# A change to a kernel

A Trainium2 kernel in raw Bass. Each change is traced through the code before it is run; then its result is given, and at the end why.

## The inputs

The reference program's inputs, by name, type and shape:

~~~text
L0_attn_x: float32 [16, 256, 128]
L0_attn_ddlerp_w: float32 [128, 128]
L0_attn_mix_r: float32 [128]
L0_attn_mix_k: float32 [128]
L0_attn_mix_v: float32 [128]
L0_attn_mix_g: float32 [128]
L0_attn_mix_w: float32 [128]
L0_attn_r_w: float32 [128, 128]
L0_attn_k_w: float32 [128, 128]
L0_attn_v_w: float32 [128, 128]
L0_attn_g_w: float32 [128, 128]
L0_attn_w_w: float32 [128, 128]
L0_attn_out_w: float32 [128, 128]
L0_attn_gn_weight: float32 [128]
L0_attn_gn_bias: float32 [128]
L0_ffn_w_gate: float32 [352, 128]
L0_ffn_w_up: float32 [352, 128]
L0_ffn_w_down: float32 [128, 352]
L0_c: float32 [16, 128]
L0_wmod: float32 [128, 768]
L1_attn_W_in: float32 [128, 512]
L1_attn_b_in: float32 [512]
L1_attn_conv_w: float32 [256, 1, 4]
L1_attn_conv_b: float32 [256]
L1_attn_W_bc: float32 [256, 512]
L1_attn_b_bc: float32 [512]
L1_attn_log_decay: float32 [256]
L1_attn_W_out: float32 [256, 128]
L1_attn_b_out: float32 [128]
L1_ffn_gate_w: float32 [128, 32]
L1_ffn_shared_gate_w: float32 [128, 256]
L1_ffn_shared_up_w: float32 [128, 256]
L1_ffn_shared_down_w: float32 [256, 128]
L1_ffn_routed_gate_w: float32 [32, 128, 256]
L1_ffn_routed_up_w: float32 [32, 128, 256]
L1_ffn_routed_down_w: float32 [32, 256, 128]
L1_c: float32 [16, 128]
L1_wmod: float32 [128, 768]
~~~

## The kernel

This version passes the check below. Parts that the changes do not touch are left out, as marked.

~~~python
from contextlib import ExitStack, contextmanager
import concourse.bass as bass
from concourse import mybir
F32 = mybir.dt.float32
I32 = mybir.dt.int32
U32 = mybir.dt.uint32
BF16 = mybir.dt.bfloat16
F32R = mybir.dt.float32r
ALU = mybir.AluOpType
ACT = mybir.ActivationFunctionType
AX = mybir.AxisListType
P = 128
B, T, D = 16, 256, 128
NTOK = B * T
BLK = 512
SEQS = BLK // T
TILES = BLK // P
NB = NTOK // BLK
# ... lines 19 to 26 left out
QBLK = 16
FF = 352
FFC = [(0, 128), (128, 128), (256, 96)]
ROUND = 1.5 * 2.0 ** 22
EXPONENT = 0x7F800000
SIXTH = float.fromhex("0x1.555558p-3")
DI = 256
CONV = 4
E = 32
FI = 256
NSLOT = NTILE + E
SA, CA, GA, SB_, CB, GB = range(6)
MAGIC = 2.0 ** 23
def blocks(eng, body, n=NB):
    with eng.Fori(0, n // 2 - 1) as i:
        for u in (0, 1):
            body(i * 2 + u, u, i, True)
# ... lines 44 to 56 stand in the diff
    load(1, 1)
    with sp.Fori(0, n // 2 - 1) as i:
        for u in (0, 1):
            used(i * 2 + u)
            load(i * 2 + (u + 2), u)
def blk(j):
    return bass.ds(j * BLK, BLK)
# ... lines 64 to 66 left out
    def sem(name):
        taken.append(nc.alloc_semaphore(name=prefix + name))
        return taken[-1]
# ... lines 70 to 72 left out
class Chain:
    def __init__(self, eng, sem):
        self.eng, self.sem, self.n = eng, sem, 0
    def link(self, ins):
        ins.then_inc(self.sem, 1)
        self.n += 1
        self.eng.wait_ge(self.sem, self.n)
def seqs(ap):
    return ap.rearrange("p (s t) -> p s t", s=SEQS)
class Norm:
    def __init__(self, nc, sb, sem, name, bank, mod, shift, scale, source_tokens):
# ... lines 84 to 100 left out
    def setup_pool(self, pool):
        pool.memset(self.half[:], -0.5).then_inc(self.s_half, 1)
        pool.wait_ge(self.s_half, 1)
    def setup_act(self, act):
        act.sem_inc(self.s_h, 1)
    def dve_stats(self, dve, j, u):
        for k in range(TILES):
            last = dve.bn_stats(self.stats[:, u, k, :], self.tokens(u, k))
        last.then_inc(self.s_stats, 1)
        dve.wait_ge(self.s_stats, j + 1)
        dve.sem_inc(self.s_seen, 1)
        for k in range(TILES):
            last = dve.bn_aggr(self.mv[:, u, k, :], self.stats[:, u, k, :])
        last.then_inc(self.s_mean, 1)
        dve.wait_ge(self.s_mean, j + 1)
        dve.tensor_scalar(self.ve[:, u, :], self.mv[:, u, :, 1], LN_EPS, None, ALU.add).then_inc(self.s_ve, 1)
    def pool_rstd(self, pool, j, u):
        pool.wait_ge(self.s_ve, j + 1)
        pool.tensor_tensor(self.rstd[:, u, :], self.ve[:, u, :], self.half[:], ALU.pow).then_inc(self.s_rstd, 1)
    def dve_normalise(self, dve, j, u):
        dve.wait_ge(self.s_rstd, j + 1)
        for k in range(TILES):
            last = dve.tensor_scalar(self.xhat[:, u, k * P:(k + 1) * P], self.tokens(u, k),
                                     self.mv[:, u, k, 0:1], self.rstd[:, u, k:k + 1],
                                     ALU.subtract, ALU.mult)
        last.then_inc(self.s_xhat, 1)
    def pe_turn(self, pe, ident, j, u):
        pe.wait_ge(self.s_xhat, j + 1)
        pe.wait_ge(self.s_h, j + 1)
        for k in range(TILES):
            last = pe.transpose(self.bank[:, k * P:(k + 1) * P], self.xhat[:, u, k * P:(k + 1) * P], ident[:])
        last.then_inc(self.s_turned, 1)
    def act_modulate(self, act, j, u, out):
        act.wait_ge(self.s_turned, j + 1)
        for s in range(SEQS):
            col = j * SEQS + s
            last = act.activation(out(s), self.bank[:, s * T:(s + 1) * T], ACT.Identity,
                                  bias=self.mod[:, self.shift, bass.ds(col, 1)],
                                  scale=self.mod[:, self.scale, bass.ds(col, 1)])
# ... lines 140 to 164 stand in the diff
def setup(nc, a, k, bank, empty, sorted_rows):
    with ExitStack() as ctx:
        sb = lambda n, s, dt=F32: ctx.enter_context(nc.sbuf_tensor("s0_" + n, s, dt))
        sem = ctx.enter_context(phase_semaphores(nc, "s0_"))
        raw = sb("raw", [P, 7, P])
        NQ = 6 * P + FF
        ffraw = sb("ffraw", [P, NQ])
        ffq = sb("ffq", [P, NQ])
        qt = quant_buffers(sb, "q", NQ)
# ... lines 174 to 185 left out
        s_clear, s_pool, s_dve, s_ident = sem("ffn_cleared"), sem("pool_steps"), sem("dve_steps"), sem("ident_made")
        s_silu, s_condp, s_condT, s_modp = sem("silu_cond"), sem("cond_turned"), sem("condT_ready"), sem("mod_ready")
        s_rawp, s_ffq, s_ffp, s_act = sem("raw_turned"), sem("ffn_quantised"), sem("ffn_turned"), sem("act_steps")
        s_const, s_adec = sem("constants_made"), sem("decay_ready")
        with nc.Block() as block:
            @block.sync
            def _(sp):
# ... lines 193 to 197 left out
                for m, name in enumerate(("gate", "up")):
# ... lines 199 to 202 left out
                    sp.dma_start(ffraw[0:FF - 2 * P, o + 2 * P:o + 3 * P], w[2 * P:FF, :]).then_inc(s_ff, 16)
                sp.dma_start(ffraw[:, 6 * P:NQ], a["L0_ffn_w_down"]).then_inc(s_ff, 16)
# ... lines 205 to 209 left out
            def _(pool):
# ... lines 211 to 221 left out
                c.link(pool.affine_select(out=k["before"][:], in_=k["before"][:], compare_op=ALU.is_gt, fill=0.0,
                                          base=0, pattern=[[1, P]], channel_multiplier=-1))
# ... lines 224 to 227 left out
                pool.wait_ge(s_dve, 1)
# ... lines 229 to 231 left out
            def _(act):
# ... lines 233 to 238 left out
                with nc.allow_non_contiguous_dma(reason="vectors of one value per partition"):
                    for dst, src in loads:
                        act.dma_start(dst, src).then_inc(s_vec, 16)
# ... lines 242 to 252 left out
                act.activation(k["w0"][:, 0:4, :], bank[0][:].rearrange("p (m e) -> p m e", e=P), ACT.Copy)
                act.activation(k["w0"][:, 4:7, :], bank[1][:, 0:3 * P].rearrange("p (m e) -> p m e", e=P), ACT.Copy)
                act.wait_ge(s_ffp, 9)
                act.activation(k["gu0"][:, 0:FF], bank[4][:, 0:FF], ACT.Copy)
                act.activation(k["gu0"][:, FF:2 * FF], bank[5][:, 0:FF], ACT.Copy)
                act.activation(k["d0"][:, 0:2, :], bank[6][:, 0:2 * P].rearrange("p (m e) -> p m e", e=P), ACT.Copy)
                act.activation(k["d0"][0:96, 2, :], bank[6][0:96, 2 * P:3 * P], ACT.Copy)
# ... lines 260 to 262 left out
                act.wait_ge(s_zero, 16)
            @block.vector
            def _(dve):
                c = Chain(dve, s_dve)
                dve.memset(ffraw[:], 0.0).then_inc(s_clear, 1)
                c.link(dve.memset(empty, 0.0))
# ... lines 269 to 276 stand in the diff
                    c.link(dve.tensor_copy(mod[:], bank[3][:, layer * 6 * B:(layer + 1) * 6 * B].rearrange("p (m b) -> p m b", m=6)))
                    for n, (scale, gate) in enumerate(((CA, GA), (CB, GB))):
                        c.link(dve.tensor_scalar(mod[:, scale, :], mod[:, scale, :], 1.0, None, ALU.add))
                        c.link(dve.scalar_tensor_tensor(out=mag[:, layer, n, :], in0=mod[:, gate, :], scalar=-1.0,
                                                        in1=mod[:, gate, :], op0=ALU.mult, op1=ALU.max))
                        c.link(dve.tensor_scalar(mag[:, layer, n, :], mag[:, layer, n, :], 0.25, None, ALU.max))
                        c.link(dve.tensor_scalar(mod[:, gate, :], mod[:, gate, :], 0.0, 2.0, ALU.is_ge, ALU.mult))
                        c.link(dve.scalar_tensor_tensor(out=mod[:, gate, :], in0=mod[:, gate, :], scalar=-1.0,
                                                        in1=mag[:, layer, n, :], op0=ALU.add, op1=ALU.mult))
                dve.wait_ge(s_ident, 1)
                dve.wait_ge(s_const, 1)
                c.link(dve.tensor_reduce(e8[:], k["ident"][:].rearrange("p (h v) -> p v h", v=DH), AX.X, ALU.add))
# ... lines 289 to 291 left out
                c.link(dve.tensor_tensor(k["centre"][:], k["ident"][:], k["mean"][:], ALU.subtract))
# ... lines 293 to 305 left out
            def _(pe):
                pe.wait_ge(s_ident, 1)
                pe.wait_ge(s_silu, 1)
                pe.transpose(bank[2][:, 0:2 * B], conds[:], k["ident"][0:2 * B, 0:2 * B]).then_inc(s_condp, 1)
# ... lines 310 to 317 left out
                for m in range(7):
                    pe.transpose(bank[m // 4][:, (m % 4) * P:(m % 4 + 1) * P], raw[:, m, :], k["ident"][:]).then_inc(s_rawp, 1)
                pe.wait_ge(s_ffq, 1)
                for m in range(2):
                    for n, (o, w) in enumerate(FFC):
                        pe.transpose(bank[4 + m][:, o:o + w], ffq[0:w, (3 * m + n) * P:(3 * m + n + 1) * P],
                                     k["ident"][0:w, 0:w]).then_inc(s_ffp, 1)
                for n, (o, w) in enumerate(FFC):
                    pe.transpose(bank[6][0:w, n * P:(n + 1) * P], ffq[:, 6 * P + o:6 * P + o + w], k["ident"][:]).then_inc(s_ffp, 1)
def attention0_in(nc, a, k, bank, out):
# ... lines 328 to 330 left out
    with ExitStack() as ctx:
        sb = lambda n, s, dt=F32: ctx.enter_context(nc.sbuf_tensor("s1_" + n, s, dt))
        sem = ctx.enter_context(phase_semaphores(nc, "s1_"))
        x = sb("x", [P, 2, TILES, D])
        hp = sb("hp", [P, 2, SEQS, T + 1])
        th, dd, diff, pp, qq, d2, sg, sw = (sb(n, [P, BLK]) for n in ("th", "dd", "diff", "pp", "qq", "d2", "sg", "sw"))
        mixed = sb("mixed", [P, n5, BLK])
        decay0 = sb("decay0", [P, 1])
        norm = Norm(nc, sb, sem, "n", bank[0], k["mod"][0], SA, CA, lambda u, t: x[:, u, t, :])
        s_x = [sem("x_loaded0"), sem("x_loaded1")]
        s_pad, s_ddp, s_tanh, s_dd = sem("pads_zeroed"), sem("ddlerp_product"), sem("tanh_ready"), sem("dd_ready")
        s_diff, s_p, s_q, s_d2, s_mix = (sem(n) for n in ("diff_ready", "pp_ready", "qq_ready", "d2_ready", "mix_ready"))
# ... lines 343 to 346 left out
        before = lambda u: hp[:, u, :, 0:T]
        bias = k["vec"]
        with nc.Block() as block:
            @block.sync
            def _(sp):
                load_pairs(sp, lambda j, u: sp.dma_start(x[:, u], xv[:, bass.ds(j * TILES, TILES), :]).then_inc(s_x[u], 16),
                           lambda j: sp.wait_ge(norm.s_xhat, j + 1))
            @block.gpsimd
            def _(pool):
                pool.sem_inc(s_dec, 1)
# ... lines 357 to 359 left out
                def body(j, u, i, more):
                    if more:
                        norm.pool_rstd(pool, j + 1, 1 - u)
                    pool.wait_ge(s_p, j + 1)
                    pool.tensor_tensor(seqs(qq[:]), before(u), seqs(pp[:]), ALU.add).then_inc(s_q, 1)
                    pool.wait_ge(s_sw, j + 1)
                    pool.tensor_tensor(out[WW][:, blk(j)], sw[:], decay0[:].to_broadcast([P, BLK]), ALU.mult).then_inc(s_dec, 1)
                blocks(pool, body)
                pool.wait_ge(s_dec, NB + 1)
                pool.memset(out[WW][:].rearrange("p (b t) -> p b t", b=B)[:, :, 0:1], 0.0)
            @block.vector
            def _(dve):
                dve.memset(hp[:, :, :, 0:1], 0.0).then_inc(s_pad, 1)
                dve.sem_inc(s_gate, 1)
# ... lines 374 to 377 left out
                def body(j, u, i, more):
                    norm.h_ready(dve, j)
                    dve.tensor_tensor(seqs(diff[:]), now(u), before(u), ALU.subtract).then_inc(s_diff, 1)
# ... lines 381 to 389 left out
                    dve.tensor_tensor(d2[:], diff[:], pp[:], ALU.subtract).then_inc(s_d2, 1)
                    dve.wait_ge(s_d2, j + 1)
                    dve.wait_ge(s_q, j + 1)
                    for n, (what, _) in enumerate(order):
                        col = (0, 1, 2, 3, 4)[what]
                        dve.scalar_tensor_tensor(out=mixed[:, n, :], in0=d2[:], scalar=bias[:, col:col + 1], in1=qq[:],
                                                 op0=ALU.mult, op1=ALU.add).then_inc(s_mix, 1)
# ... lines 397 to 444 left out
def attention0_out(nc, a, k, bank, inp, X):
    RR, KK, VV, GG, WW = range(5)
    with ExitStack() as ctx:
        sb = lambda n, s, dt=F32: ctx.enter_context(nc.sbuf_tensor("s2_" + n, s, dt))
        sem = ctx.enter_context(phase_semaphores(nc, "s2_"))
# ... lines 450 to 467 left out
        with nc.Block() as block:
# ... lines 469 to 473 left out
            def _(pool):
# ... lines 475 to 491 left out
                def main(j, u, i, more, behind):
                    if more:
                        lower_parts(j + 1, 1 - u)
                    add_pair(j, 0)
                    if behind:
                        newton(j - 1)
                    for q in range(1, NPAIR):
                        add_pair(j, q)
# ... lines 500 to 502 left out
            def _(pe):
# ... lines 504 to 537 left out
                def main(j, u, i, more, behind):
# ... lines 539 to 569 left out
            def _(dve):
                dve.sem_inc(s_kv, 2)
                dve.sem_inc(s_st, 2)
                dve.sem_inc(s_prod, 2)
                dve.sem_inc(s_pair, NPAIR)
                dve.sem_inc(s_t1, 2)
                dve.sem_inc(s_X, 1)
# ... lines 577 to 600 left out
                def tail_gate(j):
                    dve.wait_ge(s_t1, j + 3)
                    dve.scalar_tensor_tensor(out=y[:], in0=t1[:], scalar=k["vec"][:, 6:7], in1=inp[GG][:, blk(j)],
                                             op0=ALU.add, op1=ALU.mult).then_inc(s_y, 1)
# ... lines 605 to 613 left out
                def main(j, u, i, more, behind):
# ... lines 615 to 642 left out
            def _(act):
                act.sem_inc(s_xT, 1)
                act.sem_inc(s_rstd, 1)
                act.preload_act_table_set("natural_log_exp_and_others")
                act.wait_ge(s_eps, 1)
                def tail(j, u, i):
# ... lines 649 to 662 left out
                    act.activation(xT[:], bank[XB][:], ACT.Copy).then_inc(s_xT, 1)
                blocks(act, lambda j, u, i, more: tail(j, u, i))
class BlockNorm:
    def __init__(self, nc, sb, sem, k, X, turned, bank, mod, shift, scale):
        self.k, self.X, self.turned = k, X, turned
        self.xs = sb("xs", [P, 2, BLK])
        self.s_x = [sem("x_copied0"), sem("x_copied1")]
        self.s_xt = sem("x_turned")
        self.norm = Norm(nc, sb, sem, "n", bank, mod, shift, scale, lambda u, t: turned[:, t * P:(t + 1) * P])
    def sp_copies(self, sp):
        load_pairs(sp, lambda j, u: sp.dma_start(self.xs[:, u, :], self.X[:, blk(j)]).then_inc(self.s_x[u], 16),
                   lambda j: sp.wait_ge(self.s_xt, j + 1))
    def pe_turn_x(self, pe, j, u, i):
        pe.wait_ge(self.s_x[u], (i + 1) * 16)
        for t in range(TILES):
            last = pe.transpose(self.turned[:, t * P:(t + 1) * P], self.xs[:, u, t * P:(t + 1) * P], self.k["ident"][:])
        last.then_inc(self.s_xt, 1)
    def dve_stats(self, dve, j, u):
        dve.wait_ge(self.s_xt, j + 1)
        self.norm.dve_stats(dve, j, u)
    def pool(self, pool):
        self.norm.setup_pool(pool)
        self.norm.pool_rstd(pool, 0, 0)
        blocks(pool, lambda j, u, i, more: self.norm.pool_rstd(pool, j + 1, 1 - u) if more else None)
def mlp0(nc, a, k, bank, X, experts):
    with ExitStack() as ctx:
        sb = lambda n, s, dt=F32: ctx.enter_context(nc.sbuf_tensor("s3_" + n, s, dt))
# ... lines 690 to 713 stand in the diff
                    norm.h_ready(pe, j)
                    pe.wait_ge(s_hqT, j + 1)
                    for t in range(nt):
                        last = pe.transpose(H[:, t * P:(t + 1) * P], h[:, t * P:(t + 1) * P], k["ident"][:])
                    last.then_inc(s_ht, 1)
                def turn_hq(j):
                    pe.wait_ge(s_hq, j + 1)
                    for t in range(nt):
                        last = pe.transpose(H[:, t * P:(t + 1) * P], hq[:, t * P:(t + 1) * P], k["ident"][:])
                    last.then_inc(s_hqt, 1)
                def gate_up(j):
                    pe.wait_ge(s_hqT, j + 2)
                    pe.wait_ge(s_hidT, j * 3 + 3)
                    for t in range(nt):
                        pe.wait_ge(s_hid, j * nt + t + 1)
# ... lines 729 to 782 stand in the diff
                        last = dve.scalar_tensor_tensor(out=xb, in0=DOWN[:, s * T:(s + 1) * T],
# ... lines 784 to 790 stand in the diff
                    act.dma_start(experts[:, :, o:o + w], a[f"L1_ffn_routed_{name}_w"].rearrange("e p i -> p e i")).then_inc(s_w, 16)
                for c in range(2):
                    act.dma_start(experts[:, :, 2 * FI + c * D:2 * FI + (c + 1) * D],
# ... lines 794 to 821 stand in the diff
        sb = lambda n, s, dt=F32: ctx.enter_context(nc.sbuf_tensor("s4_" + n, s, dt))
        sem = ctx.enter_context(phase_semaphores(nc, "s4_"))
        bn = BlockNorm(nc, sb, sem, k, X, bank[0], bank[1], k["mod"][1], SA, CA)
        norm = bn.norm
        h = sb("h", [P, BLK])
        pad = CONV - 1
        ups = sb("ups", [P, 2, SEQS, pad + T])
        th = sb("th", [P, 2, 2, BLK])
        cv, us, bs, st, yc = (sb(n, [P, 2, BLK]) for n in ("cv", "us", "bs", "st", "yc"))
        r = sb("r", [P, BLK])
        s_pad, s_in, s_u, s_th, s_cv, s_conv, s_us = (sem(n) for n in (
            "pads_zeroed", "in_product", "u_ready", "gate_ready", "conv_steps", "conv_done", "us_ready"))
        s_bc, s_b, s_st, s_yc, s_y, s_out, s_r, s_X = (sem(n) for n in (
            "bc_product", "b_ready", "state_ready", "yc_ready", "y_ready", "out_product", "r_ready", "residual_done"))
        B_, C_, U_, G_, OUT = (bank[6], bank[7]), (bank[2], bank[3]), (bank[4], bank[5]), (bank[6], bank[7]), bank[2]
        with nc.Block() as block:
# ... lines 838 to 844 left out
            def _(pe):
# ... lines 846 to 862 left out
                def w_out(j):
# ... lines 864 to 866 left out
                    mm.then_inc(s_out, 1)
# ... lines 868 to 870 left out
                def body(j, u, i, more):
                    if more:
                        bn.pe_turn_x(pe, j + 1, 1 - u, i + u)
                    w_bc(j)
                    if more:
                        norm.pe_turn(pe, k["ident"], j + 1, 1 - u)
                        pe.wait_ge(s_b, j * 2 + 2)
                        w_in(j + 1)
                    w_out(j)
                blocks(pe, body)
            @block.vector
            def _(dve):
                dve.memset(ups[:, :, :, 0:pad], 0.0).then_inc(s_pad, 1)
                dve.sem_inc(s_conv, 1)
                def conv(j):
                    for c in range(2):
                        dve.wait_ge(s_u, j * 2 + c + 3)
                        cc = seqs(cv[:, c, :])
                        for n in range(CONV):
                            src = ups[:, c, :, pad - n:pad - n + T]
                            w = k["conv_w"][:, c, pad - n:pad - n + 1]
                            if n == 0:
                                ins = dve.tensor_scalar(cc, src, w, None, ALU.mult)
                            else:
                                dve.wait_ge(s_cv, j * (2 * pad) + (c * pad + n))
                                ins = dve.scalar_tensor_tensor(out=cc, in0=src, scalar=w, in1=cc, op0=ALU.mult, op1=ALU.add)
                            if n < pad:
                                ins.then_inc(s_cv, 1)
                            else:
                                ins.then_inc(s_conv, 1)
# ... lines 901 to 903 left out
                def body(j, u, i, more):
                    if more:
                        bn.dve_stats(dve, j + 1, 1 - u)
                    for c in range(2):
                        dve.wait_ge(s_b, j * 2 + c + 1)
                        dve.tensor_tensor_scan(st[:, c, :], k["decay1"][:, c, :], bs[:, c, :], 0.0, ALU.mult, ALU.add).then_inc(s_st, 1)
                    if more:
                        norm.dve_normalise(dve, j + 1, 1 - u)
                    for c in range(2):
                        dve.wait_ge(s_st, j * 2 + c + 1)
                        dve.wait_ge(s_bc, j * 4 + c + 3)
                        dve.scalar_tensor_tensor(out=yc[:, c, :], in0=C_[c][:], scalar=k["b_bc"][:, 2 + c:3 + c], in1=st[:, c, :],
                                                 op0=ALU.add, op1=ALU.mult).then_inc(s_yc, 1)
                    for c in range(2):
                        dve.wait_ge(s_yc, j * 2 + c + 1)
                        dve.scalar_tensor_tensor(out=yc[:, c, :], in0=th[:, u, c, :], scalar=1.0, in1=yc[:, c, :],
                                                 op0=ALU.add, op1=ALU.mult).then_inc(s_y, 1)
# ... lines 921 to 923 left out
                    dve.tensor_tensor(X[:, blk(j)], r[:], X[:, blk(j)], ALU.add).then_inc(s_X, 1)
                blocks(dve, body)
            @block.scalar
            def _(act):
                norm.setup_act(act)
                act.sem_inc(s_u, 2)
                act.sem_inc(s_th, 2)
                act.sem_inc(s_r, 1)
# ... lines 932 to 942 left out
                def silu(j):
                    for c in range(2):
                        act.wait_ge(s_conv, j * 2 + c + 2)
                        act.activation(us[:, c, :], cv[:, c, :], ACT.Silu, bias=k["conv_b"][:, c:c + 1]).then_inc(s_us, 1)
# ... lines 947 to 963 left out
def experts_in(nc, k, bank, X, logits, rows, xtok):
    with ExitStack() as ctx:
        sb = lambda n, s, dt=F32: ctx.enter_context(nc.sbuf_tensor("s5_" + n, s, dt))
        sem = ctx.enter_context(phase_semaphores(nc, "s5_"))
        bn = BlockNorm(nc, sb, sem, k, X, bank[0], bank[1], k["mod"][1], SB_, CB)
        norm = bn.norm
        h = sb("h", [P, 2, BLK])
        mx, tmx, score = (sb(n, [P, TILES]) for n in ("mx", "tmx", "score"))
        s_ht, s_lg, s_mx, s_lc, s_tmx, s_score, s_rows, s_xk, s_hk = (sem(n) for n in (
            "h_turned", "logit_product", "max_ready", "logits_kept", "tanh_ready", "score_ready", "rows_ready",
            "x_kept", "h_kept"))
        H, LG = bank[2:4], bank[4]
        with nc.Block() as block:
# ... lines 977 to 985 left out
                def body(j, u, i, more):
                    if more:
                        norm.pool_rstd(pool, j + 1, 1 - u)
                    pool.wait_ge(norm.s_h, j + 2)
                    pool.tensor_copy(X[:, blk(j)], h[:, u, :]).then_inc(s_hk, 1)
# ... lines 991 to 1008 left out
                def body(j, u, i, more):
                    if more:
                        turn_x(j + 1, 1 - u, i + u)
                    heads(j, u)
                    if more:
                        norm.pe_turn(pe, k["ident"], j + 1, 1 - u)
# ... lines 1015 to 1034 left out
            def _(act):
# ... lines 1036 to 1044 left out
                def modulate(j, u):
                    norm.act_modulate(act, j, u, lambda s: h[:, u, s * T:(s + 1) * T])
# ... lines 1047 to 1062 left out
def route(nc, k, bank, X, xtok, gate, logits, rows, slot, tile_expert, sorted_rows):
    n = NTILE * E
    with ExitStack() as ctx:
        sb = lambda m, s, dt=F32: ctx.enter_context(nc.sbuf_tensor("s6_" + m, s, dt))
        sem = ctx.enter_context(phase_semaphores(nc, "s6_"))
# ... lines 1068 to 1072 left out
        nt, end, start = sb("nt", [P, E]), sb("end", [P, E]), sb("start", [P, E])
        te = sb("te", [1, NSLOT])
        diag = sb("diag", [P, 4, D])
        sg, hid = sb("sg", [P, 2, BLK]), sb("hid", [P, 2, 2, BLK])
        past = hid[0:1].rearrange("p u m (s e) -> p (u m s) e", e=E)
        s_dve, s_hot, s_pe, s_slot, s_sc = (sem(m) for m in ("dve_steps", "hot_ready", "counted", "slots_ready", "scattered"))
        s_diag, s_gp, s_gate = (sem(m) for m in ("diagonals_ready", "gate_product", "gate_ready"))
        s_sh, s_sg, s_hid, s_down, s_scaled, s_sum = (sem(m) for m in (
# ... lines 1081 to 1086 left out
        with nc.Block() as block:
            @block.vector
            def _(dve):
# ... lines 1090 to 1098 left out
                c.link(dve.tensor_copy(beforeb[:], k["before"][:]))
# ... lines 1100 to 1117 left out
                def hidden(j, u):
                    for m in range(2):
                        dve.wait_ge(s_sg, j * 2 + m + 1)
                        dve.tensor_tensor(hid[:, u, m, :], GU[2 * m + 1][:], sg[:, m, :], ALU.mult).then_inc(s_hid, 1)
                hidden(0, 0)
                dve.wait_ge(s_gate, B // 4)
                def body(j, u, i, more):
                    if more:
                        hidden(j + 1, 1 - u)
                    dve.wait_ge(s_down, j + 1)
                    g = gate[:, bass.ds(j * SEQS, SEQS), :].unsqueeze(2).to_broadcast([P, SEQS, TILES // SEQS, D])
                    d4 = DN[u][:].rearrange("p (s t d) -> p s t d", s=SEQS, d=D)
                    s4 = diag[:].rearrange("p (s t) d -> p s t d", s=SEQS)
                    dve.wait_ge(s_sum, j + 1)
                    dve.tensor_tensor(s4, d4, g, ALU.mult).then_inc(s_scaled, 1)
                    dve.wait_ge(s_scaled, j + 3)
                    dve.tensor_tensor(xtok[:, blk(j)], xtok[:, blk(j)], diag[:].rearrange("p c d -> p (c d)"), ALU.add).then_inc(s_sum, 1)
# ... lines 1135 to 1141 left out
            def _(pe):
# ... lines 1143 to 1152 left out
                def gate_up(j):
                    for m in range(2):
                        pe.wait_ge(s_hid, j * 2 + m + 1)
                        for part in range(2):
                            o = part * FI + m * P
                            mm = pe.matmul(GU[2 * m + part][:], k["sh_gu"][:, o:o + P], X[:, blk(j)], start=True, stop=True)
                        mm.then_inc(s_sh, 1)
                gate_up(0)
                pe.wait_ge(s_slot, 1)
                def body(j, u, i, more):
                    if more:
                        gate_up(j + 1)
                    pe.wait_ge(s_hid, j * 2 + 4)
                    pe.wait_ge(s_scaled, j + 1)
                    for t in range(TILES):
                        for m in range(2):
                            mm = pe.matmul(DN[u][:, t * D:(t + 1) * D], hid[:, u, m, t * P:(t + 1) * P], k["sh_d"][:, m, :],
                                           start=(m == 0), stop=(m == 1))
                    mm.then_inc(s_down, 1)
# ... lines 1172 to 1178 left out
                def body(j, u, i, more):
                    for m in range(2):
                        act.wait_ge(s_sh, j * 2 + m + 1)
                        act.wait_ge(s_hid, j * 2 + m + 1)
                        act.activation(sg[:, m, :], GU[2 * m][:], ACT.Silu).then_inc(s_sg, 1)
# ... lines 1184 to 1190 left out
                    pool.tensor_tensor(diag[:], k["ident"][:].unsqueeze(1).to_broadcast([P, 4, D]),
                                       k["mod"][1][:, GB, q * 4:(q + 1) * 4].unsqueeze(2).to_broadcast([P, 4, D]), ALU.mult)\
# ... lines 1193 to 1198 left out
def experts_run(nc, k, bank, experts, tile_expert, sorted_rows, routed_rows):
    ew = 2 * FI + 2 * D
    GROUP, BODY, RING = 4, 8, 4
    with ExitStack() as ctx:
        sb = lambda m, s, dt=F32: ctx.enter_context(nc.sbuf_tensor("s7_" + m, s, dt))
        sem = ctx.enter_context(phase_semaphores(nc, "s7_"))
# ... lines 1205 to 1207 left out
        sg, hid, hT = (sb(m, [P, 2, FI]) for m in ("sg", "hid", "hT"))
        s_x = [sem("x_loaded0"), sem("x_loaded1")]
        s_sc = [sem(f"scattered{r}") for r in range(RING)]
        s_xt, s_xT, s_gu, s_sg, s_hid, s_ht, s_hT, s_dn, s_ok, s_tok, s_go, s_turned = (sem(m) for m in (
# ... lines 1212 to 1214 left out
        def tiles(eng, step):
# ... lines 1216 to 1224 left out
        with nc.Block() as block:
# ... lines 1226 to 1235 left out
            def _(pe):
# ... lines 1237 to 1242 left out
                def gate_up(n, u, e):
                    pe.wait_ge(s_xT, n + 3)
                    pe.wait_ge(s_hid, n + 1)
                    pe.matmul(GU[u][:], xT[:, u, :], experts[:, bass.ds(e * ew, 2 * FI)], start=True, stop=True).then_inc(s_gu, 1)
# ... lines 1247 to 1252 left out
                def down(n, u, e):
                    pe.wait_ge(s_hT, n + 3)
                    pe.wait_ge(s_ok, n + 1)
                    for c in range(2):
                        mm = pe.matmul(DN[u][:, 0:D], hT[:, u, c * P:(c + 1) * P], experts[:, bass.ds(e * ew + (2 * FI + c * D), D)],
                                       start=(c == 0), stop=(c == 1))
                    mm.then_inc(s_dn, 1)
                experts_of = {}
                def step(n, s, q):
# ... lines 1262 to 1274 left out
            def _(act):
# ... lines 1276 to 1281 left out
                def silu(n, u):
                    act.wait_ge(s_gu, n + 1)
                    act.wait_ge(s_hid, n + 1)
                    act.activation(sg[:, u, :], GU[u][:, 0:FI], ACT.Silu).then_inc(s_sg, 1)
# ... lines 1286 to 1290 left out
                def step(n, s, q):
                    if inside(n, s, 1):
                        keep_x(n + 1, (s + 1) % 2)
                    if inside(n, s, -3):
                        keep_o(n - 3, (s - 3) % BODY, q + (s - 3) // BODY)
                    if inside(n, s, 0):
                        silu(n, s % 2)
# ... lines 1298 to 1300 left out
            def _(dve):
# ... lines 1302 to 1310 left out
                def step(n, s, q):
                    if inside(n, s, 0) and s % GROUP == 0:
                        keep_tokens(n, s, q)
                    if inside(n, s, -2):
                        dve.wait_ge(s_ht, n - 1)
                        dve.tensor_copy(hT[:, s % 2, :], HT[s % 2][:, 0:FI]).then_inc(s_hT, 1)
                    if inside(n, s, 0):
                        dve.wait_ge(s_sg, n + 1)
                        dve.tensor_tensor(hid[:, s % 2, :], GU[s % 2][:, FI:2 * FI], sg[:, s % 2, :], ALU.mult).then_inc(s_hid, 1)
# ... lines 1320 to 1331 left out
def finish(nc, xtok, gate, routed_rows, out):
    with ExitStack() as ctx:
        sb = lambda m, s, dt=F32: ctx.enter_context(nc.sbuf_tensor("s8_" + m, s, dt))
        sem = ctx.enter_context(phase_semaphores(nc, "s8_"))
# ... lines 1336 to 1340 left out
        tiles = lambda x: x.rearrange("p (t d) -> p t d", d=D)
# ... lines 1342 to 1349 left out
                def body(j, u, i, more):
                    g = gate[:, bass.ds(j * SEQS, SEQS), :].unsqueeze(2).to_broadcast([P, SEQS, TILES // SEQS, D])
                    four = lambda x: x.rearrange("p (s t d) -> p s t d", s=SEQS, d=D)
                    dve.wait_ge(s_y[u], i * 16 + 16)
                    dve.wait_ge(s_st[u], i * 16 + 16)
                    dve.tensor_tensor(four(o[:, u, :]), four(y[:, u, :]), g, ALU.mult).then_inc(s_ys, 1)
                    dve.wait_ge(s_ys, j + 1)
                    dve.tensor_tensor(o[:, u, :], o[:, u, :], xtok[:, blk(j)], ALU.add).then_inc(s_o, 1)
# ... lines 1358 to 1362 left out
                def body(j, u, i, more):
                    act.wait_ge(s_o, j + 1)
                    act.dma_start(ov[:, bass.ds(j * TILES, TILES), :], tiles(o[:, u, :])).then_inc(s_st[u], 16)
# ... lines 1366 to 1368 left out
def program(nc, a, out, sorted_rows, routed_rows):
    with ExitStack() as ctx:
        def sb(name, shape, dt=F32):
            return ctx.enter_context(nc.sbuf_tensor(name, shape, dt))
        bank = [ctx.enter_context(nc.psum_tensor(f"bank{i}", [P, 512], F32)) for i in range(8)]
        k = {
            "ident": sb("ident", [P, P]), "before": sb("before", [P, P]), "ones": sb("ones", [P, P]),
# ... lines 1376 to 1382 left out
        X = sb("X", [P, NTOK])
# ... lines 1384 to 1428 left out
~~~

## The check

Each version is built for the chip and then run in the instruction-level simulator with its race detector on. The run must end, and the outputs must be finite and agree with the reference within bounds. A version can fail by a data race, a semaphore race, a deadlock, NaN or inf, wrong values, a read of memory that it has not written, or a refusal by the build. The simulator fills memory that was never written with NaN and refuses most reads of bytes that still belong to an earlier tile. The race detector takes semaphore waits and drains, with what follows from them, as order. Queue order serves between TensorE's matmuls and transposes, except in the row-tile case below; on another engine it does not order a compute instruction's write after an earlier compute instruction's read, whatever the distance. It also counts as data races, when nothing orders them, two engines on one PSUM bank and 32-partition quadrant, reads included; two matmuls from different row tiles of one tiling mode into one bank and quadrant; and two Pool instructions in which different Q7 cores both read or both write the same 16 partitions, the cores being counted from each operand's start partition. A wait on an engine's compute instruction covers its earlier compute instructions. Most reads of SBUF or PSUM bytes last written under another tensor's name are refused, padding included.

## Change 1, to the kernel above

~~~diff
--- before.py
+++ after.py
@@ -44,13 +44,13 @@
     body(n - 2, 0, n // 2 - 1, True)
     body(n - 1, 1, n // 2 - 1, False)
 def lagged(eng, main, tail):
-    main(0, 0, 0, True, 0)
-    main(1, 1, 0, True, 1)
+    main(0, 0, 0, 2, 0)
+    main(1, 1, 0, 2, 1)
     with eng.Fori(0, NB // 2 - 2) as i:
-        main(i * 2 + 2, 0, i + 1, True, 2)
-        main(i * 2 + 3, 1, i + 1, True, 2)
-    main(NB - 2, 0, NB // 2 - 1, True, 2)
-    main(NB - 1, 1, NB // 2 - 1, False, 2)
+        main(i * 2 + 2, 0, i + 1, 2, 2)
+        main(i * 2 + 3, 1, i + 1, 2, 2)
+    main(NB - 2, 0, NB // 2 - 1, 1, 2)
+    main(NB - 1, 1, NB // 2 - 1, 0, 2)
     tail(NB - 1, 1, NB // 2 - 1)
 def load_pairs(sp, load, used, n=NB):
     load(0, 0)
@@ -140,25 +140,43 @@
         last.then_inc(self.s_h, 1)
     def h_ready(self, eng, j):
         eng.wait_ge(self.s_h, j + 2)
-def quantise(dve, chain_sem, base, src, out, n, tmp, s_out):
-    nb = n // QBLK
-    am, sc, inv = tmp["am"][:, 0:nb], tmp["sc"][:, 0:nb], tmp["inv"][:, 0:nb]
-    xn, ex = tmp["xn"][:, 0:n], tmp["ex"][:, 0:n]
-    b3 = lambda a: a.rearrange("p (b k) -> p b k", k=QBLK)
-    over = lambda a: a.unsqueeze(2).to_broadcast([P, nb, QBLK])
-    def step(k, ins):
-        ins.then_inc(chain_sem, 1)
-        dve.wait_ge(chain_sem, base + k)
-    step(1, dve.tensor_reduce(am, b3(src), AX.X, ALU.max, apply_absolute_value=True))
-    step(2, dve.tensor_scalar(sc, am, SIXTH, 1e-12, ALU.mult, ALU.max))
-    step(3, dve.reciprocal(inv, sc))
-    step(4, dve.tensor_tensor(b3(xn), b3(src), over(inv), ALU.mult))
-    step(5, dve.tensor_scalar(ex.bitcast(I32), xn.bitcast(I32), EXPONENT, None, ALU.bitwise_and))
-    step(6, dve.tensor_scalar(ex, ex, 1.0, ROUND, ALU.max, ALU.mult))
-    step(7, dve.tensor_tensor(xn, xn, ex, ALU.add))
-    step(8, dve.tensor_tensor(xn, xn, ex, ALU.subtract))
-    dve.tensor_tensor(b3(out), b3(xn), over(sc), ALU.mult).then_inc(s_out, 1)
-QSTEPS = 8
+class Quantise:
+    SCALES, SPACING, ROUNDED, ALL = 1, 1, 2, 7
+    def __init__(self, tmp, n, out):
+        nb = n // QBLK
+        self.am, self.sc, self.inv = tmp["am"][:, 0:nb], tmp["sc"][:, 0:nb], tmp["inv"][:, 0:nb]
+        self.xn, self.ex, self.out = tmp["xn"][:, 0:n], tmp["ex"][:, 0:n], out
+        self.by_block = lambda a: a.rearrange("p (b k) -> p b k", k=QBLK)
+        self.over = lambda a: a.unsqueeze(2).to_broadcast([P, nb, QBLK])
+    def largest(self, dve, src, s_done, start=0, width=None):
+        width = width or src.shape[-1]
+        am = self.am[:, start // QBLK:(start + width) // QBLK]
+        dve.tensor_reduce(am, self.by_block(src), AX.X, ALU.max, apply_absolute_value=True).then_inc(s_done, 1)
+    def scales(self, dve, chain, base, s_done):
+        dve.tensor_scalar(self.sc, self.am, SIXTH, 1e-12, ALU.mult, ALU.max).then_inc(chain, 1)
+        dve.wait_ge(chain, base + 1)
+        dve.reciprocal(self.inv, self.sc).then_inc(s_done, 1)
+    def divide(self, eng, src, s_done):
+        eng.tensor_tensor(self.by_block(self.xn), self.by_block(src), self.over(self.inv), ALU.mult).then_inc(s_done, 1)
+    def spacing(self, dve, chain, base, s_done):
+        dve.tensor_scalar(self.ex.bitcast(I32), self.xn.bitcast(I32), EXPONENT, None, ALU.bitwise_and).then_inc(chain, 1)
+        dve.wait_ge(chain, base + 1)
+        dve.tensor_scalar(self.ex, self.ex, 1.0, ROUND, ALU.max, ALU.mult).then_inc(s_done, 1)
+    def rounded(self, eng, chain, base, s_done, between=None):
+        eng.tensor_tensor(self.xn, self.xn, self.ex, ALU.add).then_inc(chain, 1)
+        if between is not None:
+            between()
+        eng.wait_ge(chain, base + 1)
+        eng.tensor_tensor(self.xn, self.xn, self.ex, ALU.subtract).then_inc(chain, 1)
+        eng.wait_ge(chain, base + 2)
+        eng.tensor_tensor(self.by_block(self.out), self.by_block(self.xn), self.over(self.sc), ALU.mult).then_inc(s_done, 1)
+    def behind_scales(self, dve, src, chain, base, s_done, between=None):
+        dve.wait_ge(chain, base + 2)
+        self.divide(dve, src, chain)
+        dve.wait_ge(chain, base + 3)
+        self.spacing(dve, chain, base + 3, chain)
+        dve.wait_ge(chain, base + 5)
+        self.rounded(dve, chain, base + 5, s_done, between)
 def quant_buffers(sb, name, n):
     return {"am": sb(name + "_am", [P, n // QBLK]), "sc": sb(name + "_sc", [P, n // QBLK]),
             "inv": sb(name + "_inv", [P, n // QBLK]), "xn": sb(name + "_xn", [P, n]), "ex": sb(name + "_ex", [P, n])}
@@ -269,8 +287,13 @@
                 dve.wait_ge(s_condp, 1)
                 dve.tensor_copy(condT[:], bank[2][:, 0:2 * B]).then_inc(s_condT, 1)
                 dve.wait_ge(s_ff, 16 * 5)
-                quantise(dve, s_dve, c.n, ffraw[:], ffq[:], NQ, qt, s_ffq)
-                c.n += QSTEPS
+                q = Quantise(qt, NQ, ffq[:])
+                q.largest(dve, ffraw[:], s_dve)
+                c.n += 1
+                dve.wait_ge(s_dve, c.n)
+                q.scales(dve, s_dve, c.n, s_dve)
+                q.behind_scales(dve, ffraw[:], s_dve, c.n, s_ffq)
+                c.n += q.ALL
                 dve.wait_ge(s_modp, 12)
                 for layer in range(2):
                     mod = k["mod"][layer]
@@ -690,24 +713,43 @@
         sem = ctx.enter_context(phase_semaphores(nc, "s3_"))
         bn = BlockNorm(nc, sb, sem, k, X, bank[0], bank[1], k["mod"][0], SB_, CB)
         norm = bn.norm
-        h, hq, hqT = (sb(n, [P, BLK]) for n in ("h", "hq", "hqT"))
+        h, ht, hq, hqT = (sb(n, [P, BLK]) for n in ("h", "ht", "hq", "hqT"))
         sg = sb("sg", [P, 2, FF])
         hid, hidq = sb("hid", [P, TILES * FF]), sb("hidq", [P, TILES * FF])
         hidT = sb("hidT", [P, 3, BLK])
-        qt = quant_buffers(sb, "q", TILES * FF)
+        quant_h = Quantise(quant_buffers(sb, "qh", BLK), BLK, hq[:])
+        quant_hid = Quantise(quant_buffers(sb, "q", TILES * FF), TILES * FF, hidq[:])
         s_w = sem("experts_loaded")
-        s_ht, s_q, s_hq, s_hqt, s_hqT = (sem(n) for n in ("h_turned", "quant_steps", "h_quantised", "hq_turned", "hqT_ready"))
-        s_gu, s_sg, s_hid, s_hidq = (sem(n) for n in ("gate_up", "silu_ready", "hidden_ready", "hidden_quantised"))
+        s_ht, s_htok, s_hmax, s_hscale, s_hdiv, s_hspace, s_hsteps, s_hround, s_hq, s_hqt, s_hqT = (sem(n) for n in (
+            "h_turned", "turned_h_kept", "h_largest", "h_scales_ready", "h_divided", "h_spacing_ready", "h_steps", "h_rounding", "h_quantised", "hq_turned",
+            "hqT_ready"))
+        s_gu, s_sg, s_hid, s_max, s_steps, s_hidq = (sem(n) for n in (
+            "gate_up", "silu_ready", "hidden_ready", "hidden_largest", "quant_steps", "hidden_quantised"))
         s_hidt, s_hidT, s_down, s_X = (sem(n) for n in ("hidden_turned", "hiddenT_ready", "down_product", "residual_done"))
         H, G, U, TURN, DOWN = bank[2], (bank[3], bank[4]), (bank[5], bank[6]), (bank[3], bank[4], bank[5]), bank[7]
         nt = TILES
+        hsteps = Quantise.SCALES + Quantise.SPACING
         with nc.Block() as block:
             @block.sync
             def _(sp):
                 bn.sp_copies(sp)
             @block.gpsimd
             def _(pool):
-                bn.pool(pool)
+                norm.setup_pool(pool)
+                def values(j):
+                    pool.wait_ge(s_hscale, j + 1)
+                    quant_h.divide(pool, ht[:], s_hdiv)
+                    pool.wait_ge(s_hspace, j + 1)
+                    quant_h.rounded(pool, s_hround, j * Quantise.ROUNDED, s_hq)
+                norm.pool_rstd(pool, 0, 0)
+                norm.pool_rstd(pool, 1, 1)
+                values(0)
+                def main(j, u, i, more, behind):
+                    if more == 2:
+                        norm.pool_rstd(pool, j + 2, u)
+                    if more:
+                        values(j + 1)
+                lagged(pool, main, lambda j, u, i: None)
             @block.tensor
             def _(pe):
                 def turn_h(j):
@@ -729,54 +771,61 @@
                         x = hqT[:, t * P:(t + 1) * P]
                         pe.matmul(G[t % 2][:, 0:FF], x, k["gu0"][:, 0:FF], start=True, stop=True)
                         pe.matmul(U[t % 2][:, 0:FF], x, k["gu0"][:, FF:2 * FF], start=True, stop=True).then_inc(s_gu, 1)
-                def down(j):
+                def down(j, tiles):
                     pe.wait_ge(s_hidq, j + 1)
+                    pe.wait_ge(s_hid, tiles)
                     for c, (o, w) in enumerate(FFC):
                         for t in range(nt):
                             last = pe.transpose(TURN[c][0:w, t * P:(t + 1) * P], hidq[:, t * FF + o:t * FF + o + w], k["ident"][:])
                         last.then_inc(s_hidt, 1)
                     pe.wait_ge(s_X, j + 1)
                     for c, (o, w) in enumerate(FFC):
-                        pe.wait_ge(s_hidT, j * 3 + c + 4)
+                        pe.wait_ge(s_hidT, j * 3 + c + 7)
                         mm = pe.matmul(DOWN[:], k["d0"][0:w, c, :], hidT[0:w, c, :], start=(c == 0), stop=(c == 2))
                     mm.then_inc(s_down, 1)
                 bn.pe_turn_x(pe, 0, 0, 0)
                 norm.pe_turn(pe, k["ident"], 0, 0)
                 turn_h(0)
+                bn.pe_turn_x(pe, 1, 1, 0)
+                norm.pe_turn(pe, k["ident"], 1, 1)
                 turn_hq(0)
-                def body(j, u, i, more):
-                    if more:
-                        bn.pe_turn_x(pe, j + 1, 1 - u, i + u)
-                    gate_up(j)
-                    if more:
-                        norm.pe_turn(pe, k["ident"], j + 1, 1 - u)
+                gate_up(0)
+                def main(j, u, i, more, behind):
+                    if more == 2:
+                        bn.pe_turn_x(pe, j + 2, u, i + 1)
+                    if more:
                         turn_h(j + 1)
-                    down(j)
+                    if behind:
+                        down(j - 1, j * nt + nt + 2)
+                    if more == 2:
+                        norm.pe_turn(pe, k["ident"], j + 2, u)
                     if more:
                         turn_hq(j + 1)
-                blocks(pe, body)
+                        gate_up(j + 1)
+                lagged(pe, main, lambda j, u, i: down(j, j * nt + nt + 2))
             @block.vector
             def _(dve):
                 dve.sem_inc(s_hid, 2)
                 dve.sem_inc(s_X, 1)
-                def quant_h(j, base):
-                    dve.wait_ge(s_ht, j + 1)
-                    quantise(dve, s_q, base, H[:], hq[:], BLK, qt, s_hq)
-                bn.dve_stats(dve, 0, 0)
-                norm.dve_normalise(dve, 0, 0)
-                quant_h(0, 0)
-                def body(j, u, i, more):
-                    if more:
-                        bn.dve_stats(dve, j + 1, 1 - u)
-                    for t in range(nt):
-                        dve.wait_ge(s_sg, j * nt + t + 1)
-                        dve.tensor_tensor(hid[:, t * FF:(t + 1) * FF], U[t % 2][:, 0:FF], sg[:, t % 2, :], ALU.mult).then_inc(s_hid, 1)
-                    if more:
-                        norm.dve_normalise(dve, j + 1, 1 - u)
-                    dve.wait_ge(s_hid, j * nt + nt + 2)
-                    quantise(dve, s_q, j * (2 * QSTEPS) + QSTEPS, hid[:], hidq[:], nt * FF, qt, s_hidq)
-                    if more:
-                        quant_h(j + 1, j * (2 * QSTEPS) + 2 * QSTEPS)
+                def h_scales(j):
+                    dve.wait_ge(s_htok, j + 1)
+                    quant_h.largest(dve, ht[:], s_hmax)
+                    dve.wait_ge(s_hmax, j + 1)
+                    quant_h.scales(dve, s_hsteps, j * hsteps, s_hscale)
+                def h_spacing(j):
+                    dve.wait_ge(s_hdiv, j + 1)
+                    quant_h.spacing(dve, s_hsteps, j * hsteps + Quantise.SCALES, s_hspace)
+                def hidden(j, behind=False):
+                    for t in range(nt + 1):
+                        if t < nt:
+                            dve.wait_ge(s_sg, j * nt + t + 1)
+                            dve.tensor_tensor(hid[:, t * FF:(t + 1) * FF], U[t % 2][:, 0:FF], sg[:, t % 2, :], ALU.mult).then_inc(s_hid, 1)
+                        if t == 0 and behind:
+                            residual(j - 2)
+                        if t > 0:
+                            dve.wait_ge(s_hid, j * nt + t + 2)
+                            quant_hid.largest(dve, hid[:, (t - 1) * FF:t * FF], s_max, start=(t - 1) * FF)
+                def residual(j):
                     dve.wait_ge(s_down, j + 1)
                     for s in range(SEQS):
                         xb = X[:, bass.ds(j * BLK + s * T, T)]
@@ -784,7 +833,33 @@
                                                         scalar=k["mod"][0][:, GB, bass.ds(j * SEQS + s, 1)], in1=xb,
                                                         op0=ALU.mult, op1=ALU.add)
                     last.then_inc(s_X, 1)
-                blocks(dve, body)
+                bn.dve_stats(dve, 0, 0)
+                norm.dve_normalise(dve, 0, 0)
+                bn.dve_stats(dve, 1, 1)
+                norm.dve_normalise(dve, 1, 1)
+                h_scales(0)
+                h_spacing(0)
+                hidden(0)
+                def main(j, u, i, more, behind):
+                    if more:
+                        h_scales(j + 1)
+                    if more == 2:
+                        bn.dve_stats(dve, j + 2, u)
+                    dve.wait_ge(s_max, j * nt + nt)
+                    base = j * (Quantise.ALL - 1)
+                    quant_hid.scales(dve, s_steps, base, s_steps)
+                    if more == 2:
+                        norm.dve_normalise(dve, j + 2, u)
+                    if more:
+                        h_spacing(j + 1)
+                    if behind:
+                        dve.wait_ge(s_hidt, j * 3)
+                    quant_hid.behind_scales(dve, hid[:], s_steps, base, s_hidq)
+                    if more:
+                        hidden(j + 1, behind)
+                    elif behind:
+                        residual(j - 1)
+                lagged(dve, main, lambda j, u, i: residual(j))
             @block.scalar
             def _(act):
                 for name, o, w in (("gate", 0, FI), ("up", FI, FI)):
@@ -794,28 +869,41 @@
                                   a["L1_ffn_routed_down_w"][:, c * P:(c + 1) * P, :].rearrange("e p n -> p e n")).then_inc(s_w, 16)
                 norm.setup_act(act)
                 act.sem_inc(s_hqT, 1)
-                act.sem_inc(s_hidT, 3)
+                act.sem_inc(s_hidT, 6)
                 act.preload_act_table(ACT.Silu)
-                def stage1(j, u):
+                def modulate(j, u):
                     norm.act_modulate(act, j, u, lambda s: h[:, s * T:(s + 1) * T])
                 def copy_hq(j):
                     act.wait_ge(s_hqt, j + 1)
                     act.activation(hqT[:], H[:], ACT.Copy).then_inc(s_hqT, 1)
-                stage1(0, 0)
-                copy_hq(0)
-                def body(j, u, i, more):
+                def keep_turned(j):
+                    act.wait_ge(s_ht, j + 1)
+                    act.activation(ht[:], H[:], ACT.Copy).then_inc(s_htok, 1)
+                def silu(j):
                     for t in range(nt):
                         act.wait_ge(s_gu, j * nt + t + 1)
                         act.wait_ge(s_hid, j * nt + t + 1)
                         act.activation(sg[:, t % 2, :], G[t % 2][:, 0:FF], ACT.Silu).then_inc(s_sg, 1)
-                    if more:
-                        stage1(j + 1, 1 - u)
+                def copy_hidden(j):
                     for c, (o, w) in enumerate(FFC):
                         act.wait_ge(s_hidt, j * 3 + c + 1)
                         act.activation(hidT[0:w, c, :], TURN[c][0:w, :], ACT.Copy).then_inc(s_hidT, 1)
+                modulate(0, 0)
+                keep_turned(0)
+                modulate(1, 1)
+                copy_hq(0)
+                silu(0)
+                def main(j, u, i, more, behind):
+                    if more:
+                        keep_turned(j + 1)
+                    if behind:
+                        copy_hidden(j - 1)
+                    if more == 2:
+                        modulate(j + 2, u)
                     if more:
                         copy_hq(j + 1)
-                blocks(act, body)
+                        silu(j + 1)
+                lagged(act, main, lambda j, u, i: copy_hidden(j))
                 act.wait_ge(s_w, 64)
 def attention1(nc, k, bank, X):
     with ExitStack() as ctx:
~~~

### Trace

1. Hunks in order.
   - `lagged`: `more` becomes 2/1/0 in place of True/False.
   - `quantise` becomes class `Quantise`, with counts `SCALES, SPACING, ROUNDED, ALL = 1, 1, 2, 7`.
   - `setup`: quantises ffraw into ffq through the class, on s_dve.
   - `mlp0` declarations: adds `ht`, a second set of quantiser buffers "qh", and semaphores s_htok, s_hmax, s_hscale, s_hdiv, s_hspace, s_hsteps, s_hround, s_max and s_steps.
   - Pool: now divides and rounds h.
   - PE: `down` lags one block behind, with the norm two ahead. TURN is banks 3 to 5, DOWN bank 7, H bank 2.
   - DVE: h_scales, h_spacing, hidden, residual and main.
   - ACT: keep_turned, copy_hidden, and s_hidT starts at 6.

2. `lagged`, with NB = 8. Calls are j=0, 1, then 2..5 in the loop, all with more=2, then j=6 with 1 and j=7 with 0. `j + 2` therefore reaches 7 at j=5 and never 8. The printed users in attention0_out test only `if more:`, where 2 and 1 act as True did. Its other bodies are left out.

3. Increments on the chain in one hidden-quantiser round. `scales(dve, s_steps, base, s_steps)`: tensor_scalar +1, reciprocal +1 (s_done is the same semaphore), giving 2. `behind_scales`: divide +1 (3), bitwise_and +1 (4), max/mult +1 (5), add +1 (6), subtract +1 (7). The final multiply goes to s_done. The total is 7. The waits agree: base+1, +2, +3, +4, +5, +6, +7.

4. `setup`: `largest` adds one to s_dve, then `c.n += 1` and a wait. The round adds 7 and `c.n += q.ALL` adds 7. This is 8 in all, the old QSTEPS. The final product signals s_ffq. The count is exact.

5. h quantiser. s_hsteps gets one from `scales` (reciprocal goes to s_hscale) and one from `spacing` (the last goes to s_hspace), so `hsteps` = 2 is right. s_hround gets 2 per block, and `j * Quantise.ROUNDED` matches. Could Pool still read sc or ht when block j+1 overwrites them? `keep_turned(j+1)` follows turn_h(j+1), which has `pe.wait_ge(s_hqT, j + 2)`, thus copy_hq(j), thus s_hq of block j. h_scales(j+1) waits s_htok. That closes both. Pool touches only SBUF here, as it must.

6. Hidden quantiser in DVE main: `base = j * (Quantise.ALL - 1)` is 6j, while step 3 counts 7 increments per block. Does something make up the missing one? `largest` signals s_max, not s_steps, and nothing else increments s_steps. So the count before block j is 7j and the base is 6j.
   - j=0: base 0, every wait exact, s_steps ends at 7.
   - j=1: base 6, s_steps already 7. tensor_scalar writes sc and will make it 8. `dve.wait_ge(chain, base + 1)` asks for 7, already met. `dve.reciprocal(self.inv, self.sc)` then reads sc with no wait on its writer.
   - Next, `wait_ge(chain, base + 2)` asks 8, met by tensor_scalar, while reciprocal makes 9. The divide reads inv with no wait of this chain on the reciprocal. Likewise the bitwise_and waits 9 where the divide makes 10, and the later steps are each one short.
   - j=4: base 24 against 28 counted. j=7: base 42 against 49, so every chain wait is already met at the start.

7. Does another wait stand between tensor_scalar and reciprocal? They are adjacent in `scales`, with only the weak wait between. No drain is there. The Trainium skill's VectorE page states that the DRAIN does not make a same-engine read-after-write safe, and that AWS's compiler treats one as needing a semaphore. So sc is written and read unordered at j=1, on every schedule. For the steps inside `behind_scales` the pairs are adjacent too, xn and ex among them.

8. Is it instead a semaphore race? s_steps is incremented by DVE alone and in its order. The wait for 7 at j=1 is met by the subtract of j=0, whose completion j=0 already waited for. No two unordered increments compete, so the memory access is what fails.

9. PE `down(j-1, 4j+6)`: s_hid starts at 2 and is 4j+6 after hidden(j), so all of G and U are read before TURN overwrites banks 3 to 5. s_hidT starts at 6, and `j * 3 + c + 7` is exactly chunk c of copy_hidden(j). gate_up(j+1) waits 3j+6, which is copy_hidden(j-1) complete. In the tail, down(7) overwrites TURN after down(6) waited for 25, 26 and 27, so copy_hidden(6) is done. hidT is overwritten only behind s_hidt of the next block, whose transposes follow the earlier matmuls in PE order.

10. DOWN: down(j-1) waits s_X >= j. residual(j-2) gives j, and it is issued in hidden(j) during main(j-1), after down(j-2) stands on PE. For j=7, residual(6) comes from the `elif`, then residual(7) from the tail. Each block is added once, and no cycle appears.

11. Norm two ahead: `pe_turn_x(j+2, u, i+1)` waits s_x[u] for (i+2)*16, the right load. Bank 0 was read by normalise(j+1), which pe_turn(j+1) waited for through s_xhat. h is rewritten by modulate(j+2) after s_turned j+3, behind turn_h(j+1) on PE. hidq is guarded by `dve.wait_ge(s_hidt, j * 3)`. These close.

12. Space grows by `ht` (2 KiB) and about 4.4 KiB of qh buffers. The total cannot be formed from the printed lines.

13. Weighing: block 0 runs clean. At block 1 the hidden quantiser's waits are one increment short and grow weaker each block. Stale values could follow, but the unordered write and read of sc is met first and is certain. The forecast is a data race on VectorE.

Verdict before the run: it fails with a data race (chance of passing: 3 in 100).

### Result

The version failed with a data race.

~~~text
RaceCondition: Single-core race (core 0)
READ(s3_q_sc) without proper synchronization with prior op WRITE(s3_q_sc) which is DVE instruction #558, but this READ is only synchronized with DVE instructions through #556.
Prior Instruction I-3318 : DVE TensorScalarPtr wait:S[s3_hidden_largest]>=8 out=[dt.float32@s3_q_sc_set:[[88, 128], [1, 88]]] in=[dt.float32@s3_q_am_set:[[88, 128], [1, 88]], 0.1666666865348816, 0.000000000001] op0=AluOpType.mult reverse0=False op1=AluOpType.max reverse1=False apply_transpose=False is_tensor_scalar_addr=False is_scalar_tensor_tensor=False is_tensor_tensor_scan=False negate_second_output=False  update:S[s3_quant_steps]++1
Current Instruction I-3320 : DVE Reciprocal wait:S[s3_quant_steps]>=7 out=[dt.float32@s3_q_inv_set:[[88, 128], [1, 88]]] in=[dt.float32@s3_q_sc_set:[[88, 128], [1, 88]]]  update:S[s3_quant_steps]++1
~~~

## Trying a fix

Steps 6 and 7 found it: I-3320, the reciprocal, reads s3_q_sc after waiting s3_quant_steps for only 7, block 0's total, so I-3318 stays uncovered. `Quantise.ALL - 1` set it off. The base needs the full seven per block; `setup` and the h bases already count exactly.

~~~diff
--- before.py
+++ after.py
@@ -847,5 +847,5 @@
                         bn.dve_stats(dve, j + 2, u)
                     dve.wait_ge(s_max, j * nt + nt)
-                    base = j * (Quantise.ALL - 1)
+                    base = j * Quantise.ALL
                     quant_hid.scales(dve, s_steps, base, s_steps)
                     if more == 2:
~~~

With base 7j, block 1's reciprocal waits for 8, the increment of its own `tensor_scalar`, and the remaining waits ask for 9 to 14, each met by the instruction before. No wait exceeds its producers, so no deadlock is added. The next block's `sc` write stays behind the s_max wait, which covers the final multiply. No space is added. What remains is a second fault in the lagged order or in left-out lines; steps 9 to 11 found none. Chance of passing: 93 in 100.

The patched version passed the check.

The pass confirms the seven-increment base and shows no second fault behind it in the simulator; it does not confirm the values on a chip, where the patched version was not run. The patch cures the fault: each wait now names its own producer. It adds no wait and keeps the whole change, including the work of other engines beside the chain. No other printed base needs mending.

## Why change 1 failed

The stated check decides it: between two VectorE instructions only waits and drains order accesses. Before the change, `step` waited for every increment, and the base `j * (2 * QSTEPS)` counted both eight-step rounds of a block.

A chip could be harmed too (not run): the Trainium skill's VectorE page says the DRAIN does not make a same-engine read-after-write safe, and reports stale reads between consecutive instructions with no semaphore.

The trace in hindsight. The forecast was right, and by the real cause. Step 6 decided it by recounting the increments against the base, and step 7 ruled out another wait between the two instructions. Step 8's rejection of a semaphore race agrees with the result.

The pass of the patched version bears out, in the simulator, the order argued for TURN, DOWN, s_X and the two-ahead norm in steps 9 to 11, and settles that the space left open in step 12 suffices.

To carry over. Where a wait counts from a base that is a factor times the trip number, count the increments that really reach its semaphore per trip and compare that with the factor, at the second trip and not only the first.
